# A change to a kernel

A Trainium2 kernel in Tile for eight cores. Each change is traced through the code before it is run; then its result is given, and at the end why.

## The inputs

From the reference program:

~~~python
kernel_name = 'mk_seq_preln_d1_jaxref_r8_daf3a8'
~~~

The reference program's inputs, by name, type and shape, before any split over the cores:

~~~text
L0_attn_x: bfloat16 [1, 2048, 256]
L0_attn_global_tokens: bfloat16 [1, 16, 256]
L0_attn_ln_scale: bfloat16 [256]
L0_attn_ln_bias: bfloat16 [256]
L0_attn_Wq: bfloat16 [256, 256]
L0_attn_Wk: bfloat16 [256, 256]
L0_attn_Wv: bfloat16 [256, 256]
L0_attn_Wo: bfloat16 [256, 256]
L0_ffn_gate_w: bfloat16 [64, 256]
L0_ffn_w_gate: bfloat16 [64, 176, 256]
L0_ffn_w_up: bfloat16 [64, 176, 256]
L0_ffn_w_down: bfloat16 [64, 256, 176]
L0_ffn_sh_gate: bfloat16 [352, 256]
L0_ffn_sh_up: bfloat16 [352, 256]
L0_ffn_sh_down: bfloat16 [256, 352]
~~~

## The kernel

This version passes the check below. Parts that the changes do not touch are left out, as marked.

~~~python
import contextlib
import numpy as np
import ml_dtypes
import concourse.bass as bass
from concourse import mybir
from concourse.kernels.custom_comms.mesh import (
    tile_mesh_allgather_device,
    tile_mesh_alltoall_device,
)
BF = mybir.dt.bfloat16
F32 = mybir.dt.float32
ALU = mybir.AluOpType
ACT = mybir.ActivationFunctionType
AX = mybir.AxisListType
GROUPS = [list(range(8))]
D = 256
NEG = -30000.0
CAP = 32
# ... lines 19 to 25 stand in the diff
    p = np.arange(128)
    ident = np.eye(128, dtype=np.float32)
    upper = (p[:, None] <= p[None, :]).astype(np.float32)
    slot = np.broadcast_to(np.repeat(np.arange(CAP) + 1.0, 8)[None, :], (128, CAP * 8))
# ... lines 30 to 33 left out
    first = mask.copy()
    first[:64, :32] = NEG
    shared = np.concatenate([ident, mask, upper, slot], 1).astype(ml_dtypes.bfloat16)
    before = np.stack([np.broadcast_to((np.arange(8) < c)[None, :], (128, 8)) for c in range(8)])
    percore = np.concatenate([np.stack([first] + [mask] * 7), before], 2).reshape(8 * 128, 120).astype(ml_dtypes.bfloat16)
    return shared, percore
def kernel(tc, ins, outs):
# ... lines 41 to 46 left out
    with contextlib.ExitStack() as st:
        sb = st.enter_context(tc.sbuf_pool(name="sb", bufs=1))
        wk = st.enter_context(tc.sbuf_pool(name="wk", bufs=2))
        pp = st.enter_context(tc.psum_pool(name="pp", bufs=1))
        def mm_tile(name):
            return pp.tile([128, 512], F32, name=name, tag="mm", bufs=7)
# ... lines 53 to 55 left out
        def evac(out_ap, in_ap, eng=None):
            if eng is None:
                flip[0] ^= 1
                eng = "v" if flip[0] else "s"
            if eng == "v":
                nc.vector.tensor_copy(out_ap, in_ap)
            else:
                nc.scalar.copy(out_ap, in_ap)
        xo = sb.tile([128, 2, D], BF, name="xo")
        xh = sb.tile([32, D], BF, name="xh")
        xg = sb.tile([128, D], BF, name="xg")
        pcore = sb.tile([128, 120], BF, name="pcore")
# ... lines 68 to 76 stand in the diff
        nc.gpsimd.dma_start(out=xg[0:16], in_=ins["L0_attn_global_tokens"][0, :, :])
        lnp = sb.tile([128, 2, 2], BF, name="lnp")
        nc.gpsimd.dma_start(out=lnp[:, 0, :], in_=ins["L0_attn_ln_scale"][:].rearrange("(c p) -> p c", p=128))
        nc.gpsimd.dma_start(out=lnp[:, 1, :], in_=ins["L0_attn_ln_bias"][:].rearrange("(c p) -> p c", p=128))
        mask0 = pcore[:, 0:112]
        before = pcore[:, 112:120]
        ident = consts[:, 0:128]
        mask1 = consts[:, 128:240]
        upper = consts[:, 240:368]
        slots = consts[:, 368:624]
        def load_T(name, ap, cols=2):
            t = sb.tile([128, cols, ap.shape[0]], BF, name=name)
# ... lines 89 to 99 left out
        wdA = wdA_[:, 0, :].rearrange("p (e d) -> p e d", e=8)
        wdC = wdC_[:, 0, :].rearrange("p (e d) -> p e d", e=8)
# ... lines 102 to 110 left out
        pid_v = nc.vector.partition_id()
# ... lines 112 to 119 left out
        wkT = sb.tile([128, 2, 16, 32], BF, name="wkT")
        nc.vector.memset(wkT[:], 0.0)
        nc.vector.memset(wqT[:], 0.0)
# ... lines 123 to 130 stand in the diff
        nc.gpsimd.memset(xnh[:], 0.0)
        nc.gpsimd.tensor_copy(lns[:], lnp[:])
# ... lines 133 to 141 stand in the diff
        nc.gpsimd.tensor_copy(identf[:], ident)
        def moments(mv_ap, src, n, tag):
            bs = wk.tile([128, 6], F32, name="bs", tag="bs" + tag)
            nc.vector.bn_stats(out=bs[:n], in_=src)
            nc.vector.bn_aggr(out=mv_ap, in_=bs[:n])
        def rstd(out_ap, var_ap, n, tag, double=False):
            l = wk.tile([128, 3], F32, name="lnv", tag="lnv" + tag)
            w = var_ap.shape[1]
            b = epst[:n, 1:2] if double else epst[:n, 0:1]
            nc.scalar.activation(l[:n, 0:w], var_ap, ACT.Ln, bias=b, scale=1.0 + EPS if double else 1.0)
            nc.scalar.activation(out_ap, l[:n, 0:w], ACT.Exp, scale=-0.5)
        xn = sb.tile([128, 2, D], BF, name="xn")
# ... lines 154 to 168 left out
        def globals_in():
            pst = mm_tile("glob")
# ... lines 171 to 175 left out
        def x_transposes(t):
            for k in range(2):
                pst = tr_tile(f"xtr{t}") if k == 0 else mm_tile(f"xtr{t}")
# ... lines 179 to 181 left out
                if t == 0:
                    nc.tensor.transpose(pb[:, 0:32], xnh[:, ks], ident[:, 0:32])
                else:
                    nc.tensor.transpose(pb[:, 0:32], xn[:, 0, ks], ident[:, 96:128])
                src = bass.AP(pb.tensor, pb.offset, [list(pb.ap[0]), [64, 2], [1, 96]])
                dst = xnb[:, k, 2 * t : 2 * t + 2, 0:96]
                if k == 0:
                    nc.vector.tensor_scalar(out=dst, in0=src, scalar1=lns[:, 0, k : k + 1], scalar2=lns[:, 1, k : k + 1], op0=ALU.mult, op1=ALU.add)
                else:
                    nc.scalar.activation(dst, src, ACT.Identity, bias=lns[:, 1, k : k + 1], scale=lns[:, 0, k : k + 1])
        def make_minus():
            cols = ident.rearrange("p (g e) -> p g e", g=4)[:, :, 16:17].rearrange("p g e -> p (g e)")
            nc.vector.tensor_reduce(out=minus[:], in_=cols, axis=AX.X, op=ALU.add, negate=True)
        kT = [sb.tile([128, 4, 224], BF, name=f"kT{t}") for t in range(2)]
# ... lines 196 to 202 stand in the diff
        reps = [None, None]
        msks = [None, None]
        q1 = [sb.tile([128, 4, 128], BF, name=f"q1_{t}") for t in range(2)]
        q2 = [sb.tile([128, 4, 128], BF, name=f"q2_{t}") for t in range(2)]
        S = [{}, {}]
        masks = [mask0, mask1]
        identb = ident.rearrange("p (b q) -> p b q", b=2).unsqueeze(2).to_broadcast([128, 2, 4, 64])
        def warm(n, cols=512):
            w = mm_tile("warm")
            for i in range(n):
                nc.tensor.matmul(w[:, 0:cols], ones[:, 0:128], ones[:, 0:cols], start=True, stop=True)
        def k_proj(t):
            for cp in range(2):
                ps = mm_tile("kps")
                for c in (2 * cp, 2 * cp + 1):
                    for k in range(2):
                        nc.tensor.matmul(
# ... lines 220 to 224 left out
                            skip_group_check=True,
                        )
                dst = kT[t][:, 2 * cp : 2 * cp + 2, :].rearrange("p c n -> p (c n)")
                if cp:
# ... lines 229 to 235 stand in the diff
                    nc.tensor.matmul(
                        qps[:, c * 128 : (c + 1) * 128],
                        wqT[:, k, 4 * c : 4 * c + 4, :].rearrange("p h e -> p (h e)"),
                        xnb[:, k, 2 * t : 2 * t + 2, 32:96],
                        start=(c == 0 and k == 0),
# ... lines 241 to 247 stand in the diff
            for g in gs:
                S[t]["s1"].append(mm_tile(f"s1_{g}"))
                nc.tensor.matmul(
                    S[t]["s1"][g][:, 0:448], ident, masks[t].unsqueeze(1).to_broadcast([128, 4, 112]), start=True, stop=False, skip_group_check=True
                )
        def s1_scores(t, cs):
            s1 = S[t]["s1"]
            for c in cs:
                for b in range(2):
                    for g in range(4):
                        nc.tensor.matmul(
                            s1[g][64 * b : 64 * b + 64, c * 112 : (c + 1) * 112],
                            q1[t][32 * g : 32 * g + 32, c, 64 * b : 64 * b + 64],
                            kT[t][32 * g : 32 * g + 32, c, b * 112 : (b + 1) * 112],
                            start=False,
                            stop=(c == 3),
                            tile_position=(32 * g, 64 * b),
                            skip_group_check=True,
                        )
        def s1_max(t, gs=(0, 1, 2, 3)):
            for g in gs:
                nc.vector.tensor_reduce(
                    out=mxp[t][:, :, g, 16], in_=S[t]["s1"][g][:, 0:448].rearrange("p (c n) -> p c n", c=4), axis=AX.X, op=ALU.max
                )
# ... lines 272 to 303 left out
        def exps(t, gs=(0, 1, 2, 3)):
            s2 = S[t]["s2"]
            S[t].setdefault("pT", [])
            for g in gs:
                p_ = wk.tile([112, 512], BF, name="pT", tag=f"pT{g}")
                nc.scalar.activation(p_[:], s2[g][0:112, :], ACT.Exp)
                S[t]["pT"].append(p_)
# ... lines 311 to 318 left out
        def pv(t):
            ops = mm_tile("ops")
            o3 = ops[:, 0:272].rearrange("p (h e) -> p h e", h=16)
            for g in range(4):
                for c in range(4):
                    for b in range(2):
                        h = 4 * c + g
                        nc.tensor.matmul(
                            o3[64 * b : 64 * b + 64, h, :],
                            S[t]["pT"][g][:, (b * 4 + c) * 64 : (b * 4 + c) * 64 + 64],
# ... lines 329 to 331 left out
                            tile_position=(0, 64 * b),
                            skip_group_check=True,
                        )
            S[t]["o3"] = o3
        def pv_norm(t):
            o3 = S[t]["o3"]
            rec = wk.tile([128, 16], F32, name="rec", tag="rec")
            nc.vector.reciprocal(rec[:], o3[:, :, 16])
# ... lines 340 to 346 stand in the diff
            for k in range(2):
                nc.tensor.transpose(pst[:, k * 128 : (k + 1) * 128], onf[:, k * 128 : (k + 1) * 128], ident)
            oT = wk.tile([128, 2, 128], BF, name="oT", tag="oT")
            nc.vector.tensor_copy(oT[:], pst[:, 0:256].rearrange("p (k n) -> p k n", k=2))
            S[t]["oT"] = oT
        def o_proj(t):
            yps = mm_tile("yps")
            for k in range(2):
                nc.tensor.matmul(yps[:, 0:256], S[t]["oT"][:, k, :], woT[:, k, :], start=(k == 0), stop=(k == 1))
            nc.vector.tensor_tensor(out=x1[t][:], in0=xr[t][:], in1=yps[:, 0:256], op=ALU.add)
            moments(mvr[t][:], x1[t][:], 128, f"r{t}")
# ... lines 358 to 363 left out
        def router_prep():
            gs = wk.tile([64, 1], F32, name="gs", tag="gs")
            nc.vector.tensor_reduce(out=gs[:], in_=gw_raw[:], axis=AX.X, op=ALU.add)
            gm = wk.tile([64, 1], F32, name="gm", tag="gm")
            nc.vector.tensor_scalar(out=gm[:], in0=gs[:], scalar1=1.0 / D, scalar2=None, op0=ALU.mult)
            gwc = wk.tile([64, D], F32, name="gwc", tag="gwc")
            nc.vector.tensor_scalar(out=gwc[:], in0=gw_raw[:], scalar1=gm[:], scalar2=None, op0=ALU.subtract)
            ps = mm_tile("gwt")
            for k in range(2):
                nc.tensor.transpose(ps[:, k * 64 : k * 64 + 64], gwc[:, k * 128 : (k + 1) * 128], identf[0:64, 0:64])
            nc.vector.tensor_copy(gwT[:], ps[:, 0:128].rearrange("p (k d) -> p k d", k=2))
        def r_transpose(t):
            ps = mm_tile("x1t")
            for k in range(2):
                nc.tensor.transpose(ps[:, k * 128 : (k + 1) * 128], x1[t][:, k * 128 : (k + 1) * 128], identf[:])
# ... lines 379 to 429 stand in the diff
        shT = [sb.tile([128, 2, 352], BF, name=f"shT{z}") for z in range(2)]
        sgT, suT = shT
        sdT = sb.tile([128, 3, D], BF, name="sdT")
        def shared_w(z):
            pst = mm_tile("shw")
            pb = pst[:].bitcast(BF)
            for k in range(2):
                for m, (f0, n) in enumerate(sh):
                    nc.tensor.transpose(pb[:, k * 352 + f0 : k * 352 + f0 + n], sh_raw[0:n, z, m, k * 128 : (k + 1) * 128], ident[0:n, 0:n])
            evac(shT[z][:].rearrange("p k f -> p (k f)"), pb[:, 0:704], "v" if z else "s")
        def shared_wd():
            pst = mm_tile("shd")
            pb = pst[:].bitcast(BF)
            for m, (f0, n) in enumerate(sh):
                for r in range(2):
# ... lines 445 to 452 stand in the diff
                    for k in range(2):
                        nc.tensor.matmul(
                            ps[0:n, z * 256 : (z + 1) * 256],
                            w[:, k, f0 : f0 + n],
                            hT[:, k].rearrange("p t n -> p (t n)"),
                            start=(z == 0 and k == 0),
                            stop=(k == 1),
                            skip_group_check=True,
                        )
                s_ = wk.tile([128, 256], BF, name="shs", tag="shs")
                nc.scalar.activation(s_[0:n], ps[0:n, 0:256], ACT.Silu)
                nc.vector.tensor_tensor(out=ash[0:n, m, :], in0=s_[0:n], in1=ps[0:n, 256:512], op=ALU.mult)
        sd_chunks = [sdT[:, 0, :], sdT[:, 1, :], sdT[0:96, 2, :]]
        owT = [sb.tile([128, 16, 128], BF, name=f"owT{t}") for t in range(2)]
        sel = [sb.tile([128, 8, 64], BF, name=f"sel{t}") for t in range(2)]
        slots4 = slots.rearrange("p (s i) -> p s i", s=CAP).unsqueeze(1)
# ... lines 469 to 480 stand in the diff
            nc.vector.tensor_reduce(out=flag[:], in_=ps[0:1, 0:64], axis=AX.X, op=ALU.max)
            return flag
        def rare_load(flag):
            _, (rv,) = nc.values_load_multi_w_load_instructions(flag[:], min_val=0, max_val=4096)
            return rv
        def rare_fix(rv):
# ... lines 487 to 499 stand in the diff
                            nc.tensor.matmul(
                                bps[:, z * 64 : z * 64 + 64],
                                before[:, o : o + 1].to_broadcast([128, 128]),
                                sel[t][:, o, :],
                                start=(z == 0 and t == 0 and o == 0),
                                stop=(z == 0 and t == 1 and o == 7),
                                skip_group_check=True,
                            )
# ... lines 508 to 514 stand in the diff
                    inn = wk.tile([128, 64], F32, name="inn", tag="inn")
                    nc.vector.tensor_scalar(out=inn[:], in0=posm, scalar1=LIM, scalar2=None, op0=ALU.is_le)
                    nc.vector.tensor_tensor(out=gp[:], in0=gp[:], in1=inn[:], op=ALU.subtract)
                    nc.vector.tensor_tensor(out=wov[:, t, :], in0=gp[:], in1=wf[t][:], op=ALU.mult)
                with tc.For_i(0, 64, 1) as e:
                    fr = [sb.tile([128, 2, D], BF, name=f"fr{z}") for z in range(2)]
                    fT = [sb.tile([128, 2, 176], BF, name=f"fT{z}") for z in range(2)]
                    for z, n_ in enumerate(("L0_ffn_w_gate", "L0_ffn_w_up")):
                        wr = ins[n_][:, :, :].rearrange("e f d -> (e f) d")
                        nc.sync.dma_start(out=fr[z][:, 0, :], in_=wr[bass.ds(e * 176, 128), :])
                        nc.sync.dma_start(out=fr[z][0:48, 1, :], in_=wr[bass.ds(e * 176 + 128, 48), :])
                        pst = mm_tile("fw")
# ... lines 527 to 535 left out
                    pst = mm_tile("fw")
# ... lines 537 to 543 left out
                    for m, n in ((0, 128), (1, 48)):
                        ps = mm_tile("fgu")
                        for z in range(2):
                            for k in range(2):
                                nc.tensor.matmul(
# ... lines 549 to 553 left out
                                    skip_group_check=True,
# ... lines 555 to 557 left out
                        nc.vector.tensor_tensor(out=fa[0:n, m, :], in0=fs[0:n], in1=ps[0:n, 256:512], op=ALU.mult)
                    wcol = sb.tile([128, 2], F32, name="wcol")
                    nc.vector.tensor_copy(wcol[:].unsqueeze(2), wov[:, :, bass.ds(e, 1)])
                    for t in range(2):
                        ps = mm_tile("fy")
                        for m, n in ((0, 128), (1, 48)):
                            nc.tensor.matmul(ps[:, 0:256], fa[0:n, m, t * 128 : (t + 1) * 128], fdT[0:n, m, :], start=(m == 0), stop=(m == 1))
                        nc.vector.scalar_tensor_tensor(out=x1[t][:], in0=ps[:, 0:256], scalar=wcol[:, t : t + 1], in1=x1[t][:], op0=ALU.mult, op1=ALU.add)
        ohm = [sb.tile([128, 8, CAP, 8], BF, name=f"ohm{t}") for t in range(2)]
# ... lines 567 to 578 stand in the diff
                pst = tr_tile("owt")
                for i in range(8):
                    c, qd = 4 * c2 + i // 2, i % 2
                    for e4 in range(4):
                        nc.tensor.transpose(pst[32 * e4 : 32 * e4 + 32, i * 128 : (i + 1) * 128], ow[:, c, :, 4 * qd + e4], ident, tile_position=(0, 32 * e4))
                evac(owT[t][:, 8 * c2 : 8 * c2 + 8].rearrange("p q n -> p (q n)"), pst[:], "s")
        oh = [sb.tile([128, 8, CAP, 8], BF, name=f"oh{t}") for t in range(2)]
        xT = [sb.tile([128, 2, 8, 8 * CAP], BF, name=f"xT{t}") for t in range(2)]
        aA = [sb.tile([128, 8, 256], BF, name=f"aA{t}") for t in range(2)]
        aC = [sb.tile([128, 8, 128], BF, name=f"aC{t}") for t in range(2)]
        recv = {}
# ... lines 590 to 596 stand in the diff
                ps = mm_tile("dps")
# ... lines 598 to 604 stand in the diff
                        skip_group_check=True,
                    )
                evac(
                    xT[t][:, :, :, o * CAP : (o + 1) * CAP].rearrange("p j i s -> p j s i"),
                    ps[:].rearrange("p (j s i) -> p j s i", j=2, s=CAP),
                    eng[o],
                )
        def gate_up(t, ep):
            gA, uA, cgu = mm_tile("gA"), mm_tile("uA"), mm_tile("cgu")
            for dst, w in ((gA, wgT), (uA, wuT)):
                for e2 in range(2):
                    e = 2 * ep + e2
                    for k in range(2):
                        nc.tensor.matmul(
# ... lines 619 to 623 left out
                            skip_group_check=True,
                        )
            for z, w in enumerate((wgT, wuT)):
                for e2 in range(2):
                    e = 2 * ep + e2
                    for k in range(2):
                        for hf in range(2):
                            nc.tensor.matmul(
# ... lines 632 to 636 left out
                                tile_position=(0, 64 * hf),
# ... lines 638 to 645 left out
        def down_mm(t, qd):
            eo = wk.tile([128, 8, D], BF, name="eo", tag="eo")
            banks = {o0: mm_tile("dn") for o0 in (0, 4, 2, 6)}
            for o0, bank in banks.items():
                for oo in range(2):
                    for i in range(4):
                        e = 4 * qd + i
                        nc.tensor.matmul(
                            bank[32 * i : 32 * i + 32, oo * 256 : (oo + 1) * 256],
                            aA[t][0:112, e, (o0 + oo) * CAP : (o0 + oo + 1) * CAP],
                            wdA[0:112, e, :],
                            start=(oo == 0),
                            stop=False,
                            tile_position=(0, 32 * i),
                            skip_group_check=True,
                        )
            for o0 in (0, 2):
                for oo in range(2):
                    for i in range(4):
                        for bank, po in ((banks[o0], 0), (banks[o0 + 4], 64)):
                            e = 4 * qd + i
                            nc.tensor.matmul(
                                bank[32 * i : 32 * i + 32, oo * 256 : (oo + 1) * 256],
                                aC[t][po : po + 64, e, (o0 + oo) * CAP : (o0 + oo + 1) * CAP],
                                wdC[po : po + 64, e, :],
                                start=False,
                                stop=True,
                                tile_position=(po, 32 * i),
                                skip_group_check=True,
                            )
            return eo, banks
        def down_out(t, qd, eb):
            eo, banks = eb
            for o0, eng in ((0, "v"), (4, "s"), (2, "v"), (6, "s")):
                evac(eo[:, o0 : o0 + 2].rearrange("p o d -> p (o d)"), banks[o0][:], eng)
        def down_send(t, qd, eb, cc):
            eo = eb[0]
# ... lines 683 to 693 stand in the diff
            for m in range(3):
                nc.tensor.matmul(fps[:, 0:256], ash[0 : sh[m][1], m, t * 128 : (t + 1) * 128], sd_chunks[m], start=(m == 0), stop=False)
        def final_b(t, qd):
                fps = S[t]["fps"]
                for r in range(8):
                    nc.tensor.matmul(fps[:, 0:256], owT[t][:, 2 * r + qd, :], recv[t, qd][:, r, :], start=False, stop=(qd == 1 and r == 7))
        def final_c(t):
            fps = S[t]["fps"]
            fo = sb.tile([128, D], BF, name=f"fo{t}")
            nc.vector.tensor_tensor(out=fo[:], in0=x1[t][:], in1=fps[:, 0:256], op=ALU.add)
# ... lines 704 to 709 stand in the diff
            warm(8)
            x_norms()
            globals_in()
            s1_mask(0, [0, 1, 2, 3])
            make_minus()
            nc.scalar.copy(wkT[:, :, :, 0:16], cmp_(wkc))
            x_rstd_b()
            x_transposes(0)
            nc.vector.tensor_scalar(out=wqT[:, :, :, 0:16], in0=cmp_(wqc), scalar1=0.25, scalar2=None, op0=ALU.mult)
            x_norm_b()
            warm(2)
            k_proj(0)
            q_proj(0)
            x_transposes(1)
            s1_scores(0, [0, 1, 2, 3])
            s1_max(0)
# ... lines 726 to 729 left out
            s2_mask(0, [3])
            warm(2, 256)
# ... lines 732 to 772 stand in the diff
            gate_up(0, 0)
            o_transpose(1)
            gate_up(0, 1)
# ... lines 776 to 814 stand in the diff
            final_c(0)
            with exchange(1) as cc:
# ... lines 817 to 830 stand in the diff
~~~

## The check

Each version is built for the chip and then run in the instruction-level simulator with its race detector on. The run must end, and the outputs must be finite and agree with the reference within bounds. A version can fail by a data race, a semaphore race, a deadlock, NaN or inf, wrong values, a read of memory that it has not written, or a refusal by the build. The simulator fills memory that was never written with NaN and refuses most reads of bytes that still belong to an earlier tile. Tile gives a tile its slot at its first write; tiles of one tag take their slots in the order in which the code first writes them, while other ready work may be reordered; a deadlock over slots is found when the kernel is built.

## Change 1, to the kernel above

~~~diff
--- before.py
+++ after.py
@@ -19,7 +19,8 @@
 EXPERT_CAP = 384.0
 LIM = float(CAP)
 EPS = 1e-5
-PAY = 322
+POS = 66
+LOW = -(2.0**100)
 def input_shard_spec():
     return {}
 def _constants():
@@ -68,9 +69,9 @@
         consts = sb.tile([128, 624], BF, name="consts")
         pid = nc.sync.partition_id()
         nc.sync.dma_start(out=xo[:], in_=x[0, bass.ds(pid * 256, 256), :].rearrange("(t p) d -> p t d", p=128))
+        nc.sync.dma_start(out=xh[:], in_=x[0, bass.ds((pid * 256 + 2016) % 2048, 32), :])
         nc.scalar.dma_start(out=consts[:, 0:240], in_=cs_dram[:, 0:240])
         pid_a = nc.scalar.partition_id()
-        nc.scalar.dma_start(out=xh[:], in_=x[0, bass.ds((pid_a * 256 + 2016) % 2048, 32), :])
         nc.scalar.dma_start(out=pcore[:], in_=cp_dram[bass.ds(pid_a * 128, 128), :])
         nc.scalar.preload_act_table_set("natural_log_exp_and_others")
         nc.gpsimd.memset(xg[:], 0.0)
@@ -123,8 +124,10 @@
         minus = sb.tile([128, 1], F32, name="minus")
         mxp = [sb.tile([128, 4, 4, 32], BF, name=f"mxp{t}") for t in range(2)]
         v_aug = [sb.tile([112, 2, 16, 17], BF, name=f"vaug{t}") for t in range(2)]
-        send = [sb.tile([128, PAY], BF, name=f"send{t}") for t in range(2)]
-        lg = [sb.tile([128, 72], F32, name=f"lg{t}") for t in range(2)]
+        send_h = [sb.tile([128, D], BF, name=f"sendh{t}") for t in range(2)]
+        send_p = [sb.tile([128, POS], BF, name=f"sendp{t}") for t in range(2)]
+        lg = [sb.tile([128, 64], F32, name=f"lg{t}") for t in range(2)]
+        low = sb.tile([128, 72], BF, name="low")
         m8 = [sb.tile([128, 10], F32, name=f"m8{t}") for t in range(2)]
         lns = sb.tile([128, 2, 2], F32, name="lns")
         xnh = sb.tile([128, D], BF, name="xnh")
@@ -133,9 +136,10 @@
         for t in range(2):
             nc.gpsimd.memset(mxp[t][:], 0.0)
             nc.gpsimd.memset(v_aug[t][:, :, :, 16:17], 1.0)
-            nc.gpsimd.memset(lg[t][:, 64:72], -1e30)
-            nc.gpsimd.memset(m8[t][:, 0:2], -1e30)
-            nc.gpsimd.memset(send[t][:, 320:322], 0.0)
+            nc.gpsimd.memset(m8[t][:, 0:2], LOW)
+            nc.gpsimd.memset(send_p[t][:, 64:66], 0.0)
+        nc.gpsimd.memset(low[:, 0:64], 0.0)
+        nc.gpsimd.memset(low[:, 64:72], LOW)
         nhalf = sb.tile([128, 1], F32, name="nhalf")
         nc.gpsimd.memset(nhalf[:], -0.5)
         identf = sb.tile([128, 128], F32, name="identf")
@@ -196,7 +200,8 @@
         x1 = [sb.tile([128, D], F32, name=f"x1_{t}") for t in range(2)]
         xr = [sb.tile([128, D], F32, name=f"xr{t}") for t in range(2)]
         hT = sb.tile([128, 2, 2, 128], BF, name="hT")
-        every = [sb.tile([128, 8, PAY], BF, name=f"every{t}") for t in range(2)]
+        every_h = [sb.tile([128, 8, D], BF, name=f"everyh{t}") for t in range(2)]
+        every_p = [sb.tile([128, 8, POS], BF, name=f"everyp{t}") for t in range(2)]
         mvr = [sb.tile([128, 2], F32, name=f"mvr{t}") for t in range(2)]
         rsr = [sb.tile([128, 1], F32, name=f"rsr{t}") for t in range(2)]
         gwT = sb.tile([128, 2, 64], F32, name="gwT")
@@ -229,7 +234,7 @@
                     nc.scalar.activation(dst, ps[:, 0:448], ACT.Identity, bias=minus[:], scale=1.0)
                 else:
                     nc.vector.tensor_scalar(out=dst, in0=ps[:, 0:448], scalar1=minus[:], scalar2=None, op0=ALU.add)
-        def q_proj(t):
+        def q_proj(t, eng="s"):
             qps = mm_tile("qps")
             for c in range(4):
                 for k in range(2):
@@ -241,7 +246,7 @@
                         stop=False,
                         skip_group_check=True,
                     )
-            nc.scalar.copy(q1[t][:], qps[:].rearrange("p (c n) -> p c n", c=4))
+            evac(q1[t][:], qps[:].rearrange("p (c n) -> p c n", c=4), eng)
             S[t]["qps"] = qps
         def s1_mask(t, gs):
             S[t].setdefault("s1", [])
@@ -340,7 +345,7 @@
             on = wk.tile([128, 16, 16], BF, name="on", tag="on")
             nc.vector.tensor_tensor(out=on[:], in0=o3[:, :, 0:16], in1=rec[:].unsqueeze(2).to_broadcast([128, 16, 16]), op=ALU.mult)
             S[t]["on"] = on
-            nc.gpsimd.tensor_copy(every[t][:, 0, 0:1], rec[:, 0:1])
+            nc.gpsimd.tensor_copy(every_h[t][:, 0, 0:1], rec[:, 0:1])
         def o_transpose(t):
             onf = S[t]["on"][:].rearrange("p h e -> p (h e)")
             pst = tr_tile("otr")
@@ -379,51 +384,68 @@
             x1T = wk.tile([128, 2, 128], F32, name="x1T", tag="x1T")
             nc.scalar.copy(x1T[:], ps[:, 0:256].rearrange("p (k n) -> p k n", k=2))
             S[t]["x1T"] = x1T
+        def r_h(t, cc):
+            nc.vector.tensor_scalar(out=send_h[t][:], in0=x1[t][:], scalar1=mvr[t][:, 0:1], scalar2=rsr[t][:], op0=ALU.subtract, op1=ALU.mult)
+            S[t]["inc"] = cc.remote_dma_broadcast_einops(every_h[t][:], send_h[t][:], remote_sem=cc.sems[0], repeat="R p f -> S p R f")
+        def r_low(t):
+            lps = mm_tile("lps")
+            nc.tensor.matmul(lps[:, 0:72], ident, low[:], start=True, stop=False, skip_group_check=True)
+            S[t]["lps"] = lps
         def r_logits(t):
-            lps = mm_tile("lps")
+            lps = S[t]["lps"]
             for k in range(2):
-                nc.tensor.matmul(lps[:, 0:64], S[t]["x1T"][:, k, :], gwT[:, k, :], start=(k == 0), stop=(k == 1))
-            nc.vector.tensor_copy(lg[t][:, 0:64], lps[:, 0:64])
-            nc.vector.max(out=m8[t][:, 2:10], in_=lg[t][:, 0:64])
+                nc.tensor.matmul(lps[:, 0:64], S[t]["x1T"][:, k, :], gwT[:, k, :], start=False, stop=(k == 1), skip_group_check=True)
+            nc.vector.max(out=m8[t][:, 2:10], in_=lps[:, 0:64])
             rep = sb.tile([128, 72], F32, name=f"rep{t}")
-            nc.vector.match_replace(out=rep[:], in_to_replace=m8[t][:, 0:8], in_values=lg[t][:], imm_value=-3e30)
+            nc.vector.match_replace(out=rep[:], in_to_replace=m8[t][:, 0:8], in_values=lps[:, 0:72], imm_value=-3e30)
             msk = sb.tile([128, 64], BF, name=f"msk{t}")
             nc.vector.tensor_scalar(out=msk[:], in0=rep[:, 0:64], scalar1=-2e30, scalar2=None, op0=ALU.is_lt)
+            nc.vector.tensor_copy(lg[t][:], lps[:, 0:64])
             reps[t] = rep
             msks[t] = msk
-        def r_positions(t):
+        def r_positions(t, cc):
             cps = mm_tile("cps")
             nc.tensor.matmul(cps[:, 0:64], upper, msks[t][:], start=True, stop=True, skip_group_check=True)
             nc.tensor.matmul(cps[0:64, 64:65], msks[t][:], ones[:, 0:1], start=False, stop=True, skip_group_check=True)
-            nc.vector.tensor_scalar(out=send[t][:, 0:256], in0=x1[t][:], scalar1=mvr[t][:, 0:1], scalar2=rsr[t][:], op0=ALU.subtract, op1=ALU.mult)
-            nc.vector.tensor_tensor(out=send[t][:, 256:320], in0=cps[:, 0:64], in1=msks[t][:], op=ALU.mult)
-            nc.vector.tensor_copy(send[t][0:64, 320:321], cps[0:64, 64:65])
-            tile_mesh_allgather_device(tc, every[t][:], send[t][:], "R p f -> S p R f", replica_groups=GROUPS)
+            nc.vector.tensor_tensor(out=send_p[t][:, 0:64], in0=cps[:, 0:64], in1=msks[t][:], op=ALU.mult)
+            nc.vector.tensor_copy(send_p[t][0:64, 64:65], cps[0:64, 64:65])
+            inc = cc.remote_dma_broadcast_einops(every_p[t][:], send_p[t][:], remote_sem=cc.sems[1], repeat="R p f -> S p R f")
+            cc.wait_inc(cc.sems[0], S[t]["inc"], acquire=[every_h[t][:]])
+            cc.wait_inc(cc.sems[1], inc, acquire=[every_p[t][:]])
+        def gather(t):
+            return tc.collective(replica_groups=GROUPS, shared_outs=[every_h[t][:], every_p[t][:]], sems=2)
         wts = [None, None]
-        def weights(t):
-            ex = wk.tile([128, 64], F32, name="ex", tag="ex")
-            zz = wk.tile([128, 2], F32, name="zz", tag="zz")
-            nm = wk.tile([128, 2], F32, name="nm", tag="nm")
-            nc.vector.tensor_scalar(out=nm[:, 0:1], in0=rsr[t][:], scalar1=0.5, scalar2=None, op0=ALU.mult)
-            nc.vector.tensor_scalar(out=nm[:, 1:2], in0=m8[t][:, 2:3], scalar1=rsr[t][:], scalar2=-0.5, op0=ALU.mult, op1=ALU.mult)
-            th = wk.tile([128, 64], F32, name="th", tag="th")
-            dn = wk.tile([128, 64], F32, name="dn", tag="dn")
-            nc.scalar.activation(th[:], lg[t][:, 0:64], ACT.Tanh, bias=nm[:, 1:2], scale=nm[:, 0:1])
+        def weights(t, sfx=""):
+            ex = wk.tile([128, 64], F32, name="ex", tag="ex" + sfx)
+            zz = wk.tile([128, 2], F32, name="zz", tag="zz" + sfx)
+            nm = wk.tile([128, 2], F32, name="nm", tag="nm" + sfx)
+            nc.gpsimd.tensor_scalar(out=nm[:, 0:1], in0=rsr[t][:], scalar1=0.5, scalar2=None, op0=ALU.mult)
+            nc.gpsimd.tensor_scalar(out=nm[:, 1:2], in0=m8[t][:, 2:3], scalar1=rsr[t][:], scalar2=-0.5, op0=ALU.mult, op1=ALU.mult)
+            th = wk.tile([128, 64], F32, name="th", tag="th" + sfx)
+            dn = wk.tile([128, 64], F32, name="dn", tag="dn" + sfx)
+            nc.scalar.activation(th[:], lg[t][:], ACT.Tanh, bias=nm[:, 1:2], scale=nm[:, 0:1])
+            yield
             nc.vector.tensor_scalar(out=dn[:], in0=th[:], scalar1=-1.0, scalar2=1.0, op0=ALU.mult, op1=ALU.add)
+            yield
             nc.vector.reciprocal(dn[:], dn[:])
+            yield
             nc.vector.scalar_tensor_tensor(out=ex[:], in0=th[:], scalar=1.0, in1=dn[:], op0=ALU.add, op1=ALU.mult, accum_out=zz[:, 0:1])
-            em = wk.tile([128, 64], F32, name="em", tag="em")
+            yield
+            em = wk.tile([128, 64], F32, name="em", tag="em" + sfx)
             nc.vector.scalar_tensor_tensor(out=em[:], in0=reps[t][:, 0:64], scalar=-2e30, in1=ex[:], op0=ALU.is_lt, op1=ALU.mult, accum_out=zz[:, 1:2])
-            den = wk.tile([128, 1], F32, name="den", tag="den")
+            yield
+            den = wk.tile([128, 1], F32, name="den", tag="den" + sfx)
             nc.vector.scalar_tensor_tensor(out=den[:], in0=zz[:, 0:1], scalar=1e-20, in1=zz[:, 1:2], op0=ALU.mult, op1=ALU.add)
+            yield
             nc.vector.reciprocal(den[:], den[:])
-            w = wk.tile([128, 64], F32, name=f"w{t}", tag=f"w{t}")
+            yield
+            w = wk.tile([128, 64], BF, name=f"w{t}", tag=f"w{t}{sfx}")
             nc.vector.tensor_scalar(out=w[:], in0=em[:], scalar1=den[:], scalar2=None, op0=ALU.mult)
             wts[t] = w
         def h_transpose(t):
             pst = tr_tile("htr")
             for k in range(2):
-                nc.tensor.transpose(pst[:, k * 128 : (k + 1) * 128], send[t][:, k * 128 : (k + 1) * 128], ident)
+                nc.tensor.transpose(pst[:, k * 128 : (k + 1) * 128], send_h[t][:, k * 128 : (k + 1) * 128], ident)
             nc.vector.tensor_copy(hT[:, :, t, :], pst[:, 0:256].rearrange("p (k n) -> p k n", k=2))
         ash = sb.tile([128, 3, 256], BF, name="ash")
         sh = [(0, 128), (128, 128), (256, 96)]
@@ -445,8 +467,9 @@
                     nc.tensor.transpose(pb[0:n, m * 256 + r * 128 : m * 256 + (r + 1) * 128], sd_raw[:, r, f0 : f0 + n], ident)
             evac(sdT[:, 0:2].rearrange("p m d -> p (m d)"), pb[:, 0:512], "s")
             evac(sdT[0:96, 2, :], pb[0:96, 512:768], "s")
-        def shared_expert(ms):
+        def shared_expert(ms, steps=()):
             for m in ms:
+                next(steps, None)
                 f0, n = sh[m]
                 ps = mm_tile("shgu")
                 for z, w in enumerate((sgT, suT)):
@@ -469,12 +492,12 @@
         def own_flag():
             thr = sb.tile([64, 1], BF, name="thr")
             mx = wk.tile([64, 1], F32, name="ownmax", tag="ownmax")
-            nc.vector.tensor_tensor(out=mx[:], in0=send[0][0:64, 320:321], in1=send[1][0:64, 320:321], op=ALU.max)
+            nc.vector.tensor_tensor(out=mx[:], in0=send_p[0][0:64, 64:65], in1=send_p[1][0:64, 64:65], op=ALU.max)
             nc.vector.tensor_scalar(out=thr[:], in0=mx[:], scalar1=LIM, scalar2=1000.0, op0=ALU.is_gt, op1=ALU.mult)
             return thr
         def rare_flag(thr):
             ps = mm_tile("flag")
-            cols = [thr[:]] + [every[t][0:64, o, 320:321] for t in range(2) for o in range(8)]
+            cols = [thr[:]] + [every_p[t][0:64, o, 64:65] for t in range(2) for o in range(8)]
             for i, c in enumerate(cols):
                 nc.tensor.matmul(ps[0:1, 0:64], c, ident[0:64, 0:64], start=(i == 0), stop=(i == len(cols) - 1))
             flag = sb.tile([1, 1], mybir.dt.int32, name="flag")
@@ -487,13 +510,14 @@
             saved = list(wts)
             with tc.If(rv > int(EXPERT_CAP), preferred_fallthrough_block=False):
                 for t in range(2):
-                    weights(t)
+                    for _ in weights(t, "f"):
+                        pass
                     h_transpose(t)
                 wf = list(wts)
                 wts[:] = saved
                 bps = mm_tile("base")
                 for t in range(2):
-                    nc.vector.tensor_scalar(out=sel[t][:], in0=every[t][:, :, 256:320], scalar1=0.5, scalar2=None, op0=ALU.is_gt)
+                    nc.vector.tensor_scalar(out=sel[t][:], in0=every_p[t][:, :, 0:64], scalar1=0.5, scalar2=None, op0=ALU.is_gt)
                 for z in range(2):
                     for t in range(2):
                         for o in range(8):
@@ -508,7 +532,7 @@
                 nc.tensor.matmul(bps[:, 64:128], ones[:, 0:128], msks[0][:], start=False, stop=True, skip_group_check=True)
                 wov = sb.tile([128, 2, 64], F32, name="wov")
                 for t in range(2):
-                    posm = send[t][:, 256:320]
+                    posm = send_p[t][:, 0:64]
                     gp = wk.tile([128, 64], F32, name="gp", tag="gp")
                     nc.vector.tensor_tensor(out=gp[:], in0=bps[:, t * 64 : t * 64 + 64], in1=posm, op=ALU.add)
                     nc.vector.tensor_scalar(out=gp[:], in0=gp[:], scalar1=EXPERT_CAP, scalar2=None, op0=ALU.is_le)
@@ -567,12 +591,10 @@
         v4 = lambda a: a.rearrange("p (c i) -> p c i", c=8).unsqueeze(2)
         def own_onehot(t):
             shp = [128, 8, CAP, 8]
-            nc.vector.tensor_tensor(out=ohm[t][:], in0=v4(send[t][:, 256:320]).to_broadcast(shp), in1=slots4.to_broadcast(shp), op=ALU.is_equal)
+            nc.vector.tensor_tensor(out=ohm[t][:], in0=v4(send_p[t][:, 0:64]).to_broadcast(shp), in1=slots4.to_broadcast(shp), op=ALU.is_equal)
         def combine_weights(t):
-            wv = sb.tile([128, 64], BF, name=f"wv{t}")
-            nc.vector.tensor_copy(wv[:], wts[t][:])
             shp = [128, 8, CAP, 8]
-            nc.vector.tensor_tensor(out=ohm[t][:], in0=ohm[t][:], in1=v4(wv[:]).to_broadcast(shp), op=ALU.mult)
+            nc.vector.tensor_tensor(out=ohm[t][:], in0=ohm[t][:], in1=v4(wts[t][:]).to_broadcast(shp), op=ALU.mult)
         def combine_transposes(t, c2s):
             ow = ohm[t]
             for c2 in c2s:
@@ -590,7 +612,7 @@
         def onehot(t, os_=(0, 2, 4, 6)):
             for o in os_:
                 shp = [128, 2, CAP, 8]
-                pm = every[t][:, o : o + 2, bass.ds(pid_v * 8 + 256, 8)].unsqueeze(2)
+                pm = every_p[t][:, o : o + 2, bass.ds(pid_v * 8, 8)].unsqueeze(2)
                 nc.vector.tensor_tensor(out=oh[t][:, o : o + 2], in0=pm.to_broadcast(shp), in1=slots4.to_broadcast(shp), op=ALU.is_equal)
         def dispatch(t, os_, eng):
             for o in os_:
@@ -598,7 +620,7 @@
                 for j in range(2):
                     nc.tensor.matmul(
                         ps[:, j * 256 : (j + 1) * 256],
-                        every[t][:, o, j * 128 : (j + 1) * 128],
+                        every_h[t][:, o, j * 128 : (j + 1) * 128],
                         oh[t][:, o].rearrange("p s i -> p (s i)"),
                         start=(j == 0),
                         stop=(j == 1),
@@ -683,11 +705,51 @@
             rc, sem = recv[t, qd], cc.sems[qd]
             inc = cc.remote_dma_broadcast_einops(rc[:], eo[:], remote_sem=sem, rearrange="R p S f -> S p R f")
             cc.wait_inc(sem, inc, acquire=[rc[:]])
+        def down_half(t, qd, h):
+            if h == 0:
+                S[t]["eo"] = wk.tile([128, 2, 8, 128], BF, name="eo", tag="eo")
+            cols = slice(h * 128, (h + 1) * 128)
+            banks = [mm_tile("dn") for _ in range(2)]
+            for b, bank in enumerate(banks):
+                for oo in range(4):
+                    for i in range(4):
+                        e = 4 * qd + i
+                        nc.tensor.matmul(
+                            bank[32 * i : 32 * i + 32, oo * 128 : (oo + 1) * 128],
+                            aA[t][0:112, e, (4 * b + oo) * CAP : (4 * b + oo + 1) * CAP],
+                            wdA[0:112, e, cols],
+                            start=(oo == 0),
+                            stop=False,
+                            tile_position=(0, 32 * i),
+                            skip_group_check=True,
+                        )
+            for oo in range(4):
+                for i in range(4):
+                    for b, bank in enumerate(banks):
+                        e = 4 * qd + i
+                        nc.tensor.matmul(
+                            bank[32 * i : 32 * i + 32, oo * 128 : (oo + 1) * 128],
+                            aC[t][64 * b : 64 * b + 64, e, oo * CAP : (oo + 1) * CAP],
+                            wdC[64 * b : 64 * b + 64, e, cols],
+                            start=False,
+                            stop=True,
+                            tile_position=(64 * b, 32 * i),
+                            skip_group_check=True,
+                        )
+            for b, eng in ((0, "v"), (1, "s")):
+                evac(S[t]["eo"][:, h, 4 * b : 4 * b + 4].rearrange("p o d -> p (o d)"), banks[b][:], eng)
+        def half_send(t, h, cc):
+            return cc.remote_dma_broadcast_einops(recv[t, 1][:, h], S[t]["eo"][:, h], remote_sem=cc.sems[1 + h], rearrange="R p S f -> S p R f")
+        def half_wait(t, h, inc, cc):
+            cc.wait_inc(cc.sems[1 + h], inc, acquire=[recv[t, 1][:, h]])
         for t in range(2):
             for qd in range(2):
-                recv[t, qd] = sb.tile([128, 8, D], BF, name=f"rc{t}{qd}")
+                recv[t, qd] = sb.tile([128, 2, 8, 128] if t and qd else [128, 8, D], BF, name=f"rc{t}{qd}")
+        fall_h = sb.tile([128, 2, 8, 128], BF, name="fallh")
         def exchange(t):
-            return tc.collective(replica_groups=GROUPS, shared_outs=[recv[t, 0][:], recv[t, 1][:]], sems=2)
+            if t == 0:
+                return tc.collective(replica_groups=GROUPS, shared_outs=[recv[t, 0][:], recv[t, 1][:]], sems=2)
+            return tc.collective(replica_groups=GROUPS, shared_outs=[recv[t, 0][:], recv[t, 1][:], fall_h[:]], sems=5)
         def final_a(t):
             fps = mm_tile("fps")
             S[t]["fps"] = fps
@@ -704,6 +766,33 @@
             fall = sb.tile([128, 8, D], BF, name=f"fall{t}")
             tile_mesh_allgather_device(tc, fall[:], fo[:], "R p f -> S p R f", replica_groups=GROUPS)
             nc.sync.dma_start(out=out[0, :, :].rearrange("(o t p) d -> t p o d", t=2, p=128)[t], in_=fall[:])
+        def last_a(t):
+            S[t]["fph"] = [mm_tile(f"fps{h}") for h in range(2)]
+            for h in range(2):
+                for m in range(3):
+                    nc.tensor.matmul(
+                        S[t]["fph"][h][:, 0:128], ash[0 : sh[m][1], m, t * 128 : (t + 1) * 128], sd_chunks[m][:, h * 128 : (h + 1) * 128], start=(m == 0), stop=False
+                    )
+        def last_b(t):
+            for h in range(2):
+                for r in range(8):
+                    nc.tensor.matmul(S[t]["fph"][h][:, 0:128], owT[t][:, 2 * r, :], recv[t, 0][:, r, h * 128 : (h + 1) * 128], start=False, stop=False)
+        def last_c(t, h):
+            for r in range(8):
+                nc.tensor.matmul(S[t]["fph"][h][:, 0:128], owT[t][:, 2 * r + 1, :], recv[t, 1][:, h, r, :], start=False, stop=(r == 7))
+        def last_send(t, cc):
+            fo = sb.tile([128, 2, 128], BF, name="foh")
+            incs = []
+            for h in range(2):
+                nc.vector.tensor_tensor(out=fo[:, h], in0=x1[t][:, h * 128 : (h + 1) * 128], in1=S[t]["fph"][h][:, 0:128], op=ALU.add)
+                incs.append(cc.remote_dma_broadcast_einops(fall_h[:, h], fo[:, h], remote_sem=cc.sems[3 + h], repeat="R p f -> S p R f"))
+            for h in range(2):
+                cc.wait_inc(cc.sems[3 + h], incs[h], acquire=[fall_h[:, h]])
+            for h in range(2):
+                nc.sync.dma_start(
+                    out=out[0, :, h * 128 : (h + 1) * 128].rearrange("(o t p) d -> t p o d", t=2, p=128)[t],
+                    in_=fall_h[:, h],
+                )
         ET = mybir.EngineType
         nc.gpsimd.tensor_copy(wdC_[0:64], wdC_[64:128])
         with tc.manual_schedule(engines={ET.PE, ET.Activation, ET.DVE}):
@@ -732,41 +821,40 @@
             s2_scores(0)
             exps(0)
             router_prep()
+            q_proj(1, "v")
             warm(2)
-            q_proj(1)
+            s1_mask(1, [0, 1, 2])
             v_proj(1)
             residual(0)
             residual(1)
             pv(0)
+            s1_mask(1, [3])
+            s1_scores(1, [0, 1, 2, 3])
             pv_norm(0)
-            s1_mask(1, [0, 1])
+            s1_max(1, [0])
             o_transpose(0)
-            s1_mask(1, [2])
+            s1_max(1, [1])
             o_proj(0)
-            s1_mask(1, [3])
+            s1_max(1, [2])
+            r_low(0)
             warm(1)
             r_transpose(0)
-            s1_scores(1, [0, 1, 2, 3])
             r_rstd(0)
-            s1_max(1, [0])
-            r_logits(0)
-            warm(2)
-            r_positions(0)
-            s1_max(1, [1, 2, 3])
+            with gather(0) as cc:
+                r_h(0, cc)
+                r_logits(0)
+                warm(2)
+                r_positions(0, cc)
+            s1_max(1, [3])
             s2_mask(1, [0, 1, 2])
             shared_w(0)
             max_in(1)
             s2_mask(1, [3])
             s2_scores(1)
+            exps(1)
+            own_onehot(0)
             onehot(0)
-            exps(1, [0])
-            dispatch(0, [0, 1], "vs")
-            exps(1, [1])
-            dispatch(0, [2, 3], "  vs")
-            exps(1, [2])
-            dispatch(0, [4, 5], "    vs")
-            exps(1, [3])
-            dispatch(0, [6, 7], "      vs")
+            dispatch(0, range(8), "vsvsvsvs")
             nc.scalar.preload_act_table_set("silu_and_others")
             pv(1)
             pv_norm(1)
@@ -776,39 +864,48 @@
             o_proj(1)
             r_rstd(1)
             h_transpose(0)
-            gate_up(0, 2)
-            r_transpose(1)
-            shared_w(1)
-            gate_up(0, 3)
-            r_logits(1)
-            eo = down_mm(0, 0)
-            r_positions(1)
+            r_low(1)
+            with gather(1) as cc:
+                gate_up(0, 2)
+                r_transpose(1)
+                r_h(1, cc)
+                shared_w(1)
+                gate_up(0, 3)
+                r_logits(1)
+                eo = down_mm(0, 0)
+                r_positions(1, cc)
             down_out(0, 0, eo)
             thr = own_flag()
+            w0 = weights(0)
             with exchange(0) as cc:
                 down_send(0, 0, eo, cc)
                 h_transpose(1)
                 shared_wd()
+                next(w0)
                 eo = down_mm(0, 1)
+                next(w0)
                 down_out(0, 1, eo)
                 down_send(0, 1, eo, cc)
-            shared_expert([0, 1, 2])
             onehot(1, (0, 2))
+            shared_expert([0, 1, 2], w0)
             flag = rare_flag(thr)
             onehot(1, (4, 6))
             rare_fix(rare_load(flag))
             dispatch(1, range(8), "vsvsvsvs")
-            weights(0)
-            own_onehot(0)
+            for _ in w0:
+                pass
             combine_weights(0)
             gate_up(1, 0)
-            weights(1)
+            gate_up(1, 1)
+            w1 = weights(1)
+            next(w1)
             combine_transposes(0, [0])
-            gate_up(1, 1)
             own_onehot(1)
+            for _ in w1:
+                pass
+            gate_up(1, 2)
             combine_weights(1)
             combine_transposes(0, [1])
-            gate_up(1, 2)
             final_a(0)
             final_b(0, 0)
             final_b(0, 1)
@@ -817,14 +914,17 @@
                 eo = down_mm(1, 0)
                 down_out(1, 0, eo)
                 down_send(1, 0, eo, cc)
+                gate_up(1, 3)
                 combine_transposes(1, [0])
-                gate_up(1, 3)
+                down_half(1, 1, 0)
+                i0 = half_send(1, 0, cc)
+                down_half(1, 1, 1)
+                i1 = half_send(1, 1, cc)
+                half_wait(1, 0, i0, cc)
+                half_wait(1, 1, i1, cc)
                 combine_transposes(1, [1])
-                eo = down_mm(1, 1)
-                down_out(1, 1, eo)
-                down_send(1, 1, eo, cc)
-            final_a(1)
-            final_b(1, 0)
-            warm(8, 256)
-            final_b(1, 1)
-            final_c(1)
+                last_a(1)
+                last_b(1)
+                last_c(1, 0)
+                last_c(1, 1)
+                last_send(1, cc)
~~~

### Trace

1. Hunks in order.
- Constants: `PAY` goes; `POS = 66` and `LOW = -(2.0**100)` arrive.
- The `xh` load moves from the scalar to the sync queue.
- `send`/`every` split into `send_h`/`every_h` (256 columns) and `send_p`/`every_p` (66). `lg` shrinks to 64, and a bf16 `low` [128,72] is added with its memsets.
- `q_proj` gains `eng`; the `pv_norm` marker copy writes `every_h`.
- `r_h`, `r_low` and `gather` (2 sems) are new. `r_logits` reads PSUM, and `r_positions` sends and waits.
- `weights` becomes a generator with tag suffixes and a bf16 `w`, stepped by `shared_expert`.
- `own_flag`, `rare_flag`, `rare_fix`, `own_onehot`, `onehot` and `dispatch` are renamed or reindexed.
- `down_half`, `half_send`, `half_wait`, `last_*`, `fall_h` and a 5-semaphore `exchange(1)` are new.
- The schedule is reordered.

2. `xh`: does the sync register serve? `pid = nc.sync.partition_id()` precedes the new line. For pid 0 the start is 2016, and 2016+32 = 2048. For pid 7, (1792+2016)%2048 = 1760. Both are in bounds.

3. Logits. `low` is 0 in columns 0..63 and -2^100 in 64..71. The identity matmul with `start=True` clears the bank's bits and writes 72 columns. The two fp32 matmuls use `start=False` on 0:64. The Trainium skill's PSUM page says a matmul without the first flag adds where the bit is set, so the first adds onto 0 and the second onto the first's result. Products 0·LOW are zero, and -2^100 is exact in bf16 and fp32. Nothing else starts a group in that bank while `lps` lives.

4. Top-k. `m8[:, 0:2]` holds LOW and `m8[:, 2:8]` the six largest. `match_replace` searches `lps[:, 0:72]`, so two LOW entries and six logits become -3e30. LOW is about -1.27e30, above the -2e30 threshold, so it would not be mistaken for a replaced value; only 0:64 is thresholded anyway. Legality: VectorE may read PSUM, each of these instructions has one PSUM tensor, and `m8` is in SBUF. `lg` is copied afterwards and has exactly 64 columns, all written before `Tanh` reads `lg[t][:]`.

5. Payload. `send_p` columns 0:64 come from `cps*msk`. Column 64 rows 0..63 come from the count; rows 64..127 and column 65 from `memset(send_p[t][:, 64:66], 0.0)`. All 66 columns are written before the broadcast. `send_h` is fully written by `r_h`, after `r_rstd` in both halves. `onehot` uses `pid_v * 8`, reaching 56..63 for pid 7, which fits with the 256 offset gone. `rare_flag` and `own_flag` read column 64.

6. Gather semaphores: can one wait be met by another's increments? `r_h` sends on `cc.sems[0]`, `r_positions` on `cc.sems[1]`; each is waited with its own `inc` and acquires its own tile. `dispatch` reads `every_h` and `onehot` reads `every_p`, both after the waits in code. `every_p` has no local marker write, unlike `every_h`. It is in `shared_outs` of the same collective, and `fall` in `final_c` is likewise filled only from remote. No earlier local access of `every_p` exists for a peer's write to collide with.

7. PSUM slots, `mm` with 7. Under the manual order a slot deadlocks only if its release comes later in code, so live tiles are counted.
- After `s1_mask(1, [3])`: qps, four s1 and ops make 6.
- At `r_low(0)`: qps and `s1_3` remain, since maxima 0,1,2 and `yps` are finished; lps makes 3.
- Next, x1t and then cps add one at a time; lps ends with the `lg` copy.
- `r_low(1)` plus `gate_up` gives 1+3, and x1t or shw fits beside it.
- `r_positions(1)`: four dn and cps make 5.
- Tail: `down_half` takes 2 at a time, `last_a` takes 2.
No allocation reaches an eighth.

8. Attention reorder. `q_proj(1, "v")` writes `q1[1]` before `s1_scores(1)`; the s1 list is appended 0,1,2 then 3, before the scores. `s1_max` 0,1,2,3 all precede `max_in(1)`. The call filling `kT[1]` is among lines left out, but none of the moved printed calls is it, and lines 726-729 precede the whole moved block. `exps(1)` now runs whole before `dispatch`; `pT` tags are per g with two buffers, so `pv(1)` finds its data.

9. Generator. The first `next(w0)` emits up to `Tanh`, the second `dn`. `shared_expert` steps three times: reciprocal, `ex`, `em`. `for _ in w0` does the rest and sets `wts[0]` before `combine_weights(0)`. Would `next((), None)` raise? A tuple is no iterator, so the default would fail, but the only printed call passes `w0`. In between, `rare_fix` uses suffix "f" tags, so it takes no `w0` slot; it restores `wts`, and `w0` overwrites entry 0 later. `nm` on GpSimd reads only SBUF (`rsr`, `m8`). Writing `w` in bf16 replaces the old `wv` cast, giving the same rounding on the common path.

10. `down_half`. Bank b, column block oo is destination 4b+oo. `aA` uses (4b+oo)·32; `aC` uses partitions 64b and oo·32, at most 128 columns. Old code paired destination 0 with partition 0 and 4 with 64, so the mapping agrees. Each bank holds 4·128 fp32 = 2 KiB. The oo=0 start clears only quadrant i, before later blocks there. Is there a row-tile collision? In the second loop bank 0 only sees row 0 and bank 1 only row 64. The preceding 112-row matmuls use rows of both tiles in the same column tile, so a 64-row matmul of the same column shares their array cells; other columns are other PSUM quadrants. The PSUM page's collision concerns the same bank and quadrant.

11. Order of experts: `gate_up(1, 3)` now precedes `down_half(1, 1, 0)`, so e=4..7 of `aA[1]` and `aC[1]` exist. `eo` is its tag's fourth tile with two buffers; the slot's former user, `eo(0,1)`, was sent in `exchange(0)`, already closed. Both h halves of `eo` are evacuated before their own send.

12. Tail semaphores: 0 for qd 0, 1 and 2 for halves, 3 and 4 for output halves; five distinct, matching `sems=5`. `recv[1,1]` is [128,2,8,128] and `last_c` reads `[:, h, r, :]`. `last_b` uses `owT` 2r, `last_c` 2r+1, matching `2 * r + qd`. Each fph bank starts at m=0 and stops at r=7 of its own half. `fall_h[:, h]` is waited on before the sync DMA reads it, and both column halves of `out` are written for t=1; t=0 comes from `final_c(0)`.

13. Cross-core waiting: each wait follows its own send in code, and every core runs the same order. A peer's half sends depend on the qd 0 exchange at most, never on a later wait here. No cycle appears.

14. Weighing. The riskiest new access is the peers' write of `every_p` and its read by `onehot`, closed by `cc.wait_inc(cc.sems[1], inc, acquire=[every_p[t][:]])`. Next is the in-PSUM `match_replace`, closed by the `low` matmul writing all 72 columns. What remains is the unseen collective builder's handling of several sends per collective. The forecast is a pass.

Verdict before the run: it passes the check (chance of passing: 82 in 100).

### Result

The version passed the check.

## Why change 1 passed

A near version deadlocked:

~~~text
concourse.bass_interp.DeadlockException: Deadlock detected!
Tile zz_1174 (needed by I-1172, BassTileConditionalBlock from kernel.py::511) is waiting for a slot of tag 'zz' (without tag= or offset=, a tile's tag is its name) of pool 'wk' (bufs=2); only 1 of that tag's slots is held (by zz_1023), but this control-flow block can't start until as many are free as its body uses.
If the tiles on a line above must be live at the same time, raise bufs= for their tag or give some of them another tag.
Core 0, ins I-1338, InstMatmult from kernel.py::621 deadlocked waiting for instruction I-1334, InstMatmult from kernel.py::588 to start in instruction I-1338
[cut]
~~~

From that version to this one:

~~~diff
--- before.py
+++ after.py
@@ -416,12 +416,12 @@
             return tc.collective(replica_groups=GROUPS, shared_outs=[every_h[t][:], every_p[t][:]], sems=2)
         wts = [None, None]
-        def weights(t):
-            ex = wk.tile([128, 64], F32, name="ex", tag="ex")
-            zz = wk.tile([128, 2], F32, name="zz", tag="zz")
-            nm = wk.tile([128, 2], F32, name="nm", tag="nm")
+        def weights(t, sfx=""):
+            ex = wk.tile([128, 64], F32, name="ex", tag="ex" + sfx)
+            zz = wk.tile([128, 2], F32, name="zz", tag="zz" + sfx)
+            nm = wk.tile([128, 2], F32, name="nm", tag="nm" + sfx)
             nc.gpsimd.tensor_scalar(out=nm[:, 0:1], in0=rsr[t][:], scalar1=0.5, scalar2=None, op0=ALU.mult)
             nc.gpsimd.tensor_scalar(out=nm[:, 1:2], in0=m8[t][:, 2:3], scalar1=rsr[t][:], scalar2=-0.5, op0=ALU.mult, op1=ALU.mult)
-            th = wk.tile([128, 64], F32, name="th", tag="th")
-            dn = wk.tile([128, 64], F32, name="dn", tag="dn")
+            th = wk.tile([128, 64], F32, name="th", tag="th" + sfx)
+            dn = wk.tile([128, 64], F32, name="dn", tag="dn" + sfx)
             nc.scalar.activation(th[:], lg[t][:], ACT.Tanh, bias=nm[:, 1:2], scale=nm[:, 0:1])
             yield
@@ -432,13 +432,13 @@
             nc.vector.scalar_tensor_tensor(out=ex[:], in0=th[:], scalar=1.0, in1=dn[:], op0=ALU.add, op1=ALU.mult, accum_out=zz[:, 0:1])
             yield
-            em = wk.tile([128, 64], F32, name="em", tag="em")
+            em = wk.tile([128, 64], F32, name="em", tag="em" + sfx)
             nc.vector.scalar_tensor_tensor(out=em[:], in0=reps[t][:, 0:64], scalar=-2e30, in1=ex[:], op0=ALU.is_lt, op1=ALU.mult, accum_out=zz[:, 1:2])
             yield
-            den = wk.tile([128, 1], F32, name="den", tag="den")
+            den = wk.tile([128, 1], F32, name="den", tag="den" + sfx)
             nc.vector.scalar_tensor_tensor(out=den[:], in0=zz[:, 0:1], scalar=1e-20, in1=zz[:, 1:2], op0=ALU.mult, op1=ALU.add)
             yield
             nc.vector.reciprocal(den[:], den[:])
             yield
-            w = wk.tile([128, 64], BF, name=f"w{t}", tag=f"w{t}")
+            w = wk.tile([128, 64], BF, name=f"w{t}", tag=f"w{t}{sfx}")
             nc.vector.tensor_scalar(out=w[:], in0=em[:], scalar1=den[:], scalar2=None, op0=ALU.mult)
             wts[t] = w
@@ -511,5 +511,5 @@
             with tc.If(rv > int(EXPERT_CAP), preferred_fallthrough_block=False):
                 for t in range(2):
-                    for _ in weights(t):
+                    for _ in weights(t, "f"):
                         pass
                     h_transpose(t)
~~~

The place most likely to break is the split of `weights(0)` around `rare_fix`. `w0 = weights(0)` is started by two `next(w0)` calls and advanced by `shared_expert([0, 1, 2], w0)`, and only finished by `for _ in w0:` after `rare_fix(rare_load(flag))`. So when the `tc.If` block is reached, `zz` of `w0` is written by `accum_out=zz[:, 0:1]` and still needed by the `den` step; its slot is held.

Inside the block `weights` runs for t = 0 and 1, so in the near version the body uses two slots of `zz`, as of the other tags of `weights` except `w0` and `w1`, which it uses once each. The pool `wk` has `bufs=2`. The message states the deciding rule: the control-flow block cannot start until as many slots are free as its body uses. One `zz` slot held and two needed by the body make three against two. The last reader of `zz_1023` comes after the block, and under `manual_schedule` it stays there, so the build found a deadlock.

The line that keeps this version right is `for _ in weights(t, "f"):` with `tag="zz" + sfx`: the block draws on `zzf`, which nothing outside it holds. The tags `ex`, `em`, `den` and `w0` are separated in the same way. `wf = list(wts)` and `wts[:] = saved` keep the two results apart.

On a chip. No chip run of this version is shown, and a pass in the simulator leaves that open.

The trace in hindsight. The forecast was right. Step 9 decided it: `rare_fix` uses suffix "f" tags, "so it takes no `w0` slot". It named the protection but not the rule in the message, that a block cannot start until as many slots are free as its body uses, nor that without the suffix the body takes two slots of `zz`.

Step 12's "five distinct" agrees with `sems=5`.

Step 7 agrees with the printed calls where it says of `r_low(0)` that "qps and `s1_3` remain", but any use of qps or the s1 banks in left-out lines cannot be checked. Its method, "so live tiles are counted", is incomplete: by the rule in the message, a control-flow block can't start until as many slots are free as its body uses, and the step never counts the `mm` tiles of the `tc.If` body (`base`, `fw`, `fgu`, `fy`). Its "No allocation reaches an eighth" was therefore not shown. The pass settles that no slot deadlock exists. Step 8 also leaned on left-out lines for `kT[1]`.

To carry over. When a helper is split so that its tiles stay live across a `tc.If` whose body calls the same helper, count, for each tag of which the body's own tiles alone fit `bufs`, the slots held at the block by tiles that the body does not touch plus those that the body takes against `bufs`, or check that the body has tags of its own.
